# A change to a kernel

A Trainium2 kernel in raw Bass. Each change is traced through the code before it is run; then its result is given, and at the end why.

## The inputs

The reference program's inputs, by name, type and shape:

~~~text
x: float32 [4, 256, 256]
ctx_1024: float32 [4, 256, 128]
g_xattn: float32 [1]
g_ffn: float32 [1]
L0_xattn_in_proj_w: float32 [256, 128]
L0_xattn_conv_w: float32 [256, 4]
L0_xattn_conv_b: float32 [256]
L0_xattn_x_proj_w: float32 [40, 256]
L0_xattn_dt_proj_w: float32 [256, 8]
L0_xattn_dt_proj_b: float32 [256]
L0_xattn_A_log: float32 [256, 16]
L0_xattn_D: float32 [256]
L0_ffn_w_gate: float32 [1024, 256]
L0_ffn_w_up: float32 [1024, 256]
L0_ffn_w_down: float32 [256, 1024]
~~~

## The kernel

This version passes the check below. Parts that the changes do not touch are left out, as marked.

~~~python
import math
from contextlib import ExitStack
import concourse.bass as bass
from concourse import mybir
F32 = mybir.dt.float32
BF16 = mybir.dt.bfloat16
ALU = mybir.AluOpType
ACT = mybir.ActivationFunctionType
AX = mybir.AxisListType
P = 128
B, L, E = 4, 256, 256
DM, DS, DR, DC = 128, 16, 8, 4
I = 1024
HALF = E // P
LC = L // P
NI = I // P
NB = 2
STEPS = DS // NB
DVE_DRIVES = 2
AHEAD = 4
RING = 4
STATES = 3
LN_EPS = 1e-5
Q_EPS = 1e-5
QB = 128.0
MAGIC = 1.5 * 2.0 ** 23
FOLDS = NI.bit_length() - 1
DVE_COLS = 88
DT0 = 96
class Chain:
    def __init__(self, sem, per_batch):
        self.sem, self.per_batch = sem, per_batch
    def begin(self, eng, batch):
        self.eng, self.base, self.count = eng, batch * self.per_batch, 0
        return self
    def __call__(self, ins):
        self.count += 1
        ins.then_inc(self.sem, 1)
        self.eng.wait_ge(self.sem, self.base + self.count)
    def end(self):
        assert self.count == self.per_batch, (self.count, self.per_batch)
def gated_ssm_ffn(nc, x, ctx_1024, g_xattn, g_ffn, in_proj_w, conv_w, conv_b, x_proj_w, dt_proj_w, dt_proj_b,
                  A_log, D, w_gate, w_up, w_down, ident, hadamard, out):
    stack = ExitStack()
    with stack:
        def sb(name, shape, dt=F32):
            return stack.enter_context(nc.sbuf_tensor(name, shape, dt))
        def sem(name):
            return stack.enter_context(nc.semaphore(name))
# ... lines 50 to 80 left out
        mr1 = sb("mr1", [P, B * LC])
        zn = sb("zn", [P, HALF, L])
        sz = sb("sz", [P, HALF, L])
        szT = sb("szT", [P, LC, E])
        conv = sb("conv", [P, HALF, L])
# ... lines 86 to 99 left out
        BT = sb("BT", [P, 2, LC, DS])
# ... lines 101 to 141 left out
        BC, GP, UP = (stack.enter_context(nc.psum_tensor(n, [P, 2 * 512], F32)) for n in ("BC", "GP", "UP"))
        PB, PC = BC[:, 0:512], BC[:, 512:1024]
        PY = stack.enter_context(nc.psum_tensor("PY", [P, 512], F32))
        yg = PY[:].rearrange("p (c e) -> p c e", c=LC)
        X = stack.enter_context(nc.psum_tensor("X", [P, 512], F32))[:]
# ... lines 147 to 194 left out
        def front_bank(n):
            return bank4 if n < 2 else X
        def BT_part(n):
            return (X if n == 0 else front_bank(n))[:, L:L + LC * DS]
        def duT_bank(n):
            return bank4 if n == 1 else X
        def dt_bank(n):
            return bank5 if n < 2 else X
        def gateT_bank(k):
            return bank6 if k == 0 else X
        def tokens_bank(f):
            return bank6 if f == 0 else X
        def drive_bank(h):
            return (PB, bank7)[h]
        def ffn_bank(f, t):
            return (GP, UP)[t] if f == B - 1 else GP
        def transform_bank(f, t):
            if f < B - 2:
                return GP
            return BC if (f, t) in ((B - 2, 1), (B - 1, 0)) else UP
        def q2_bank(f, t):
            if f < B - 2:
                return bank6
            return X if (f, t) == (B - 1, 1) else PY[:]
        def drives_before(m):
            return m - DVE_DRIVES
        def du_of(n, eng, ops):
            if n >= 2:
                eng.wait_ge(pe_duT, n - 1)
            eng.wait_ge(delta_ready, n + 1)
            ops.tensor_tensor(du[:, n % 2], delta[:, n % 2], u[:, n % 3], ALU.mult).then_inc(du_ready, 1)
# ... lines 226 to 278 left out
        def _(pe):
# ... lines 280 to 303 left out
            def first_in_proj():
                pe.wait_ge(dve_setup, 2)
                for h in range(HALF):
                    last = nc.tensor.matmul(bank4[:, L * h:L * (h + 1)], inw0T[:, P * h:P * (h + 1)], ctxT[:, 0, :],
                                            start=True, stop=True)
                last.then_inc(pe_xin, 1)
# ... lines 310 to 341 left out
            def B_T(n):
                for c in range(LC):
                    for h in range(HALF):
                        last = nc.tensor.matmul(BT_part(n)[:, DS * c:DS * (c + 1)], u[:, n % 3, h, P * c:P * (c + 1)],
                                                xpwT[:, h, 0:DS], start=(h == 0), stop=(h == HALF - 1))
                return last
            def du_T(n):
                pe.wait_ge(du_ready, n + 1)
                if n == 0:
                    pe.wait_ge(act_BT, 1)
                elif n == 1:
                    pe.wait_ge(dve_split, 2)
                    pe.wait_ge(act_high0, 2)
                    pe.wait_ge(act_BT, 2)
                elif n == 2:
                    pe.wait_ge(act_conv, 2)
                else:
                    pe.wait_ge(act_qT, 2)
                for h in range(HALF):
                    for c in range(LC):
                        last = nc.tensor.transpose(duT_bank(n)[:, E * c + P * h:E * c + P * (h + 1)],
                                                   du[:, n % 2, h, P * c:P * (c + 1)], id32[:])
                last.then_inc(pe_duT, 1)
            def C_rows(m):
                b, j = divmod(m, STEPS)
                pe.wait_ge(dve_split, b + 1)
                pe.wait_ge(act_high0, b + 1)
                if m >= 1:
                    pe.wait_ge(dve_prod, m)
                else:
                    pe.wait_ge(act_setup, 4)
                for n in range(NB):
                    last = nc.tensor.matmul(PC[:, L * n:L * (n + 1)], row_pick(DS + NB * j + n), bc3[:, b, :],
                                            start=True, stop=True)
                last.then_inc(pe_C, 1)
            def row_pick(r):
                return sel[:, r:r + 1].to_broadcast([3 * 2 * DS, P])
            def accumulate(g):
                b, j = divmod(g, STEPS)
                pe.wait_ge(dve_prod, g + 1)
                if j == 0 and b >= 1:
                    pe.wait_ge(dve_x2, b)
                for h in range(HALF):
                    for n in range(NB):
                        for c in range(LC):
                            last = nc.tensor.matmul(PY[:, E * c + P * h:E * c + P * (h + 1)],
                                                    prod[:, g % RING, h, n, P * c:P * (c + 1)], id32[:],
                                                    is_transpose=True, start=(j == 0 and h == n == c == 0), stop=False,
                                                    skip_group_check=True)
                last.then_inc(pe_acc, 1)
                if j == STEPS - 1:
                    pe.wait_ge(pool_diag, 1)
                    for h in range(HALF):
                        for c in range(LC):
                            last = nc.tensor.matmul(PY[:, E * c + P * h:E * c + P * (h + 1)],
                                                    u[:, b % 3, h, P * c:P * (c + 1)], diag[:, h],
                                                    start=False, stop=(h == HALF - 1 and c == LC - 1),
                                                    skip_group_check=True)
                    last.then_inc(pe_y, 1)
            def in_proj(n, h):
                if h > 0:
                    pass
                elif n == 1:
                    pe.wait_ge(act_setup, 4)
                    pe.wait_ge(dve_split, n)
                    pe.wait_ge(act_high0, n)
                    pe.wait_ge(act_dtlo, n)
                elif n == 2:
                    pe.wait_ge(act_duT, 1)
                else:
                    pe.wait_ge(act_szT, n - 1)
                for d in range(DC):
                    last = nc.tensor.matmul(front_bank(n)[:, L * h + d:L * (h + 1)],
                                            inwT[:, DC - 1 - d, P * h:P * (h + 1)], ctxT[:, n, 0:L - d],
                                            start=(d == 0), stop=(d == DC - 1))
                if h == HALF - 1:
                    last.then_inc(pe_xin, 1)
            def x_dbl(n):
                pe.wait_ge(act_u, n + 1)
                if n == 0:
                    pe.wait_ge(act_setup, 1)
                if n >= 2:
                    pe.wait_ge(act_conv, n - 1)
                if n == 3:
                    pe.wait_ge(act_duT, n)
                for h in range(HALF):
                    last = nc.tensor.matmul(front_bank(n)[0:DT0 + DR, 0:L], xpwT[:, h, :], u[:, n % 3, h, :],
                                            start=(h == 0), stop=(h == HALF - 1))
                if n >= 1:
                    last = B_T(n)
                last.then_inc(pe_xdbl, 1)
# ... lines 433 to 446 left out
            def gate_T(k):
# ... lines 448 to 455 left out
                for h in range(HALF):
                    for c in range(LC):
                        last = nc.tensor.transpose(gateT_bank(k)[:, E * c + P * h:E * c + P * (h + 1)],
                                                   sz[:, h, P * c:P * (c + 1)], id32[:])
                last.then_inc(pe_szT, 1)
            def tokens_T(f):
                pe.wait_ge(dve_q, f + 1)
                if f == 0:
                    pe.wait_ge(dve_wT, 6)
                elif f + 1 < B:
                    pe.wait_ge(act_szT, f + 2)
                else:
                    pe.wait_ge(act_szT, B)
                    pe.wait_ge(act_qT, B - 1)
                for c in range(LC):
                    for h in range(HALF):
                        last = nc.tensor.transpose(tokens_bank(f).bitcast(BF16)[:, L * h + P * c:L * h + P * (c + 1)],
                                                   q[:, c, P * h:P * (h + 1)], id16[:])
                last.then_inc(pe_qT, 1)
            def gate(f, t):
                if f < B - 1:
                    pe.wait_ge(act_qT, f + 1)
                else:
                    pe.wait_ge(dve_qT, 1)
                if f == 0 and t == 0:
                    pe.wait_ge(dve_wT, 6)
                    pe.wait_ge(act_duT, 2)
                elif f < B - 1 and t == 0:
                    pe.wait_ge(act_tq, LC * f)
                elif f < B - 1:
                    pe.wait_ge(act_sg, LC * f + 1)
                elif t == 0:
                    pe.wait_ge(act_tp, LC * f)
                else:
                    pe.wait_ge(act_tq, LC * f - 1)
                tokens_by(f, t, wgT, pe_gate)
            def up(f, t):
                if f == B - 1:
                    pe.wait_ge(act_sg, LC * f + t + 1)
                elif t == 0:
                    pe.wait_ge(act_sg, LC * f + 2)
                else:
                    pe.wait_ge(dve_mul, LC * f + 1)
                tokens_by(f, t, wuT, pe_up)
# ... lines 500 to 506 left out
            def inter_T(f, t):
                if f < B - 1:
                    pe.wait_ge(pool_fold, LC * f + t + 1)
                else:
                    pe.wait_ge(dve_fold, FOLDS * (t + 1))
                    pe.wait_ge(pool_fold_last, FOLDS * (t + 1))
                if t == 1:
                    pe.wait_ge(act_tp, LC * f + 1)
                    if f < B - 2:
                        pe.wait_ge(act_tq, LC * f + 1)
                elif f < B - 1:
                    pe.wait_ge(dve_mul, LC * f + 2)
                for a in range(NI):
                    last = nc.tensor.transpose(GP[:, P * a:P * (a + 1)], fold[:, t, P * a:P * (a + 1)], id32[:])
                last.then_inc(pe_tp, 1)
            def hadamard_mm(f, t):
                pe.wait_ge(act_tp, LC * f + t + 1)
                if f == t == 0:
                    pe.wait_ge(ld_had, 16)
                if f == B - 2:
                    pe.wait_ge(dve_scan, HALF * B * STEPS)
                    if t == 0:
                        pe.wait_ge(dve_out, LC * (B - 2))
                    else:
                        pe.wait_ge(dve_prod, B * STEPS)
                elif (f, t) == (B - 1, 0):
                    pe.wait_ge(act_tq, LC * f)
                elif f == B - 1:
                    pe.wait_ge(dve_mul, LC * f + 2)
                dst = transform_bank(f, t)
                for a in range(NI):
                    last = nc.tensor.matmul(dst[:, P * a:P * (a + 1)], hT[:, t, a, :], had[:], start=True, stop=True)
                last.then_inc(pe_h, 1)
            def q2_T(f, t):
                pe.wait_ge(dve_q2, LC * f + t + 1)
                if f < B - 2:
                    if f + t > 0:
                        pe.wait_ge(dve_out, LC * f + t)
                    else:
                        pe.wait_ge(act_qT, 1)
                elif (f, t) == (B - 2, 0):
                    pe.wait_ge(dve_x2, B)
                elif (f, t) != (B - 1, 1):
                    pe.wait_ge(dve_out, LC * f + t)
                else:
                    pe.wait_ge(dve_qT, 1)
                for a in range(NI):
                    last = nc.tensor.transpose(q2_bank(f, t).bitcast(BF16)[:, P * a:P * (a + 1)],
                                               q2[:, t, P * a:P * (a + 1)], id16[:])
                last.then_inc(pe_q2T, 1)
            def down(f, t):
                if f < B - 2:
                    pe.wait_ge(act_q2T, LC * f + t + 1)
                else:
                    pe.wait_ge(dve_q2T, LC * (f - B + 2) + t + 1)
                for a in range(NI):
                    last = nc.tensor.matmul(q2_bank(f, t)[:, 0:E], q2T[:, t, a, :], wdT[:, a, :],
                                            start=(a == 0), stop=(a == NI - 1))
                last.then_inc(pe_dn, 1)
            def weight_sum():
                pe.wait_ge(wabs_done, 3)
                pe.wait_ge(act_szT, 1)
                nc.tensor.matmul(bank6[:, 0:3], onesf[:], wsum[:], start=True, stop=True).then_inc(pe_wsum, 1)
            def weight_T(i):
                m, part = divmod(i, 2)
                pe.wait_ge(dve_wq, m + 1)
                if i == 0:
                    pe.wait_ge(dve_winv, 1)
                if i >= 2:
                    pe.wait_ge(dve_wT, i - 1)
                if i == 1:
                    pe.wait_ge(act_spread, 2)
                bk = (bank6 if i % 2 == 0 else bank5).bitcast(BF16)
                for k in range(8):
                    if m < 2:
                        blk = wq[:, m].rearrange("p (a h c) -> p h a c", a=NI, h=HALF)[:, part, k, :]
                    else:
                        a, oh = 4 * part + k // 2, k % 2
                        blk = wq[:, m].rearrange("p (o a c) -> p o a c", o=HALF, a=NI)[:, oh, a, :]
                    last = nc.tensor.transpose(bk[:, P * k:P * (k + 1)], blk, id16[:])
                last.then_inc(pe_wT, 1)
            setup()
            first_in_proj()
            setup_weights()
            pe.wait_ge(dve_consts, 1)
            x_dbl(0)
            dt_proj(0)
            B_rows(0)
            B_T(0).then_inc(pe_BT, 1)
            setup_late()
            B_rows(1)
            in_proj(1, 0)
            du_T(0)
            in_proj(1, 1)
            C_rows(0)
            x_dbl(1)
            for k in range(B):
                p, f, n = k - 2, k - 1, k + 2
                old, new, front = p >= 0, f >= 0, n < B
                for s in range(STEPS):
                    g = STEPS * k + s
                    if DVE_DRIVES <= g + 2 < B * STEPS:
                        drive_rows(g + 2, 0)
                        drive_rows(g + 2, 1)
                    if s == 3:
                        if new:
                            tokens_T(f)
                    if g + 1 < B * STEPS:
                        C_rows(g + 1)
                    accumulate(g)
                    if s == 0:
                        if k == 0:
                            dt_proj(1)
                            gate_T(0)
                        if 1 <= k < B - 1:
                            dt_proj(k + 1)
                        if old:
                            hadamard_mm(p, 0)
                    if s == 1:
                        if k == 0:
                            weight_sum()
                        if k >= 1:
                            gate_T(k)
                        if old:
                            inter_T(p, 1)
                    if s == 2:
                        if old:
                            q2_T(p, 0)
                        if front:
                            in_proj(n, 0)
                        if old:
                            hadamard_mm(p, 1)
                    if s == 3:
                        if k == 0:
                            du_T(1)
                        if old:
                            down(p, 0)
                        if new:
                            gate(f, 0)
                        if front:
                            in_proj(n, 1)
                        if new:
                            gate(f, 1)
                    if s == 4:
                        if k == 0:
                            weight_T(0)
                            weight_T(1)
                        if 1 <= k < B - 1:
                            du_T(k + 1)
                        if new:
                            up(f, 0)
                        if old:
                            q2_T(p, 1)
                    if s == 5:
                        if k == 0:
                            weight_T(2)
                            weight_T(3)
                        if new:
                            up(f, 1)
                        if old:
                            down(p, 1)
                    if s == 6:
                        if k == 0:
                            weight_T(4)
                            weight_T(5)
                        if front:
                            x_dbl(n)
                    if s == 7:
                        if new:
                            inter_T(f, 0)
            p, f = B - 2, B - 1
            hadamard_mm(p, 0)
            inter_T(p, 1)
            tokens_T(f)
            hadamard_mm(p, 1)
            gate(f, 0)
            q2_T(p, 0)
            gate(f, 1)
            up(f, 0)
            up(f, 1)
            down(p, 0)
            inter_T(f, 0)
            hadamard_mm(f, 0)
            q2_T(p, 1)
            inter_T(f, 1)
            down(p, 1)
            hadamard_mm(f, 1)
            q2_T(f, 0)
            q2_T(f, 1)
            down(f, 0)
            down(f, 1)
        @block.scalar
        def _(act):
            def setup_loads():
                act.dma_start(id32[:], ident).then_inc(ld_consts, 16)
                act.dma_start(cw[:], conv_w.rearrange("(h p) k -> p h k", p=P)).then_inc(ld_taps, 16)
                act.dma_start(gates[:, 0:1], g_xattn.partition_broadcast(P)).then_inc(ld_gate, 16)
                act.dma_start(gates[:, 1:2], g_ffn.partition_broadcast(P)).then_inc(ld_gate, 16)
                act.dma_start(alog[:], A_log.rearrange("(h p) n -> p h n", p=P)).then_inc(ld_gate, 16)
            def copy_B(m):
                act.wait_ge(pe_B, m + 1)
                nc.scalar.copy(Bs[:, m], PB.rearrange("p (n l) -> p n l", n=NB)).then_inc(act_B, 1)
            def decays(m):
                b, j = divmod(m, STEPS)
                act.wait_ge(delta_ready, b + 1)
                if m >= RING:
                    act.wait_ge(dve_scan, HALF * (m - RING + 1))
                for h in range(HALF):
                    for n in range(NB):
                        last = nc.scalar.activation(decay[:, m % RING, h, n, 1:L], delta[:, b % 2, h, 1:L], ACT.Exp,
                                                    bias=zero_c[:], scale=aneg[:, h, NB * j + n:NB * j + n + 1])
                last.then_inc(act_decay, 1)
            def copy_BT(n):
                if n == 0:
                    act.wait_ge(pe_BT, 1)
                else:
                    act.wait_ge(pe_xdbl, n + 1)
                if n >= 2:
                    act.wait_ge(pool_drive, drives_before(STEPS * (n - 1)))
                nc.scalar.copy(BT[:, n % 2], BT_part(n).rearrange("p (c k) -> p c k", c=LC)).then_inc(act_BT, 1)
            def copy_duT(n):
                act.wait_ge(pe_duT, n + 1)
                if n >= 2:
                    act.wait_ge(pool_drive, drives_before(STEPS * (n - 1)))
                nc.scalar.copy(duT[:, n % 2], duT_bank(n).rearrange("p (c e) -> p c e", c=LC)).then_inc(act_duT, 1)
            def conv_out(n):
                act.wait_ge(pe_xin, n + 1)
                act.wait_ge(act_u, n)
                for h in range(HALF):
                    last = nc.scalar.activation(conv[:, h, :], X[:, L * h:L * (h + 1)], ACT.Identity, bias=cb[:, h:h + 1])
                last.then_inc(act_conv, 1)
            def silu_u(n):
                if n == 1:
                    act.wait_ge(pe_xin, n + 1)
                    for h in range(HALF):
                        last = nc.scalar.activation(u[:, n, h], bank4[:, L * h:L * (h + 1)], ACT.Silu, bias=cb[:, h:h + 1])
                    last.then_inc(act_u, 1)
                else:
                    act.wait_ge(act_conv, n - 1)
                    if n >= 3:
                        act.wait_ge(du_ready, n - 2)
                        act.wait_ge(pe_y, n - 2)
                    nc.scalar.activation(u[:, n % 3], conv[:], ACT.Silu, bias=zero_c[:]).then_inc(act_u, 1)
            def silu_z(n):
                act.wait_ge(pool_zn, n + 1)
                if n >= 1:
                    act.wait_ge(pe_szT, n)
                nc.scalar.activation(sz[:], zn[:], ACT.Silu, bias=zero_c[:]).then_inc(act_sz, 1)
            def high_pieces(n):
                act.wait_ge(pe_xdbl, n + 1)
                if n >= 1:
                    act.wait_ge(dve_split, n)
                nc.scalar.copy(high[:], front_bank(n)[0:2 * 2 * DS, 0:L]).then_inc(act_high, 1)
                nc.scalar.copy(bc3[4 * DS:6 * DS, n], front_bank(n)[4 * DS:6 * DS, 0:L]).then_inc(act_high0, 1)
            def dt_rows(n):
                act.wait_ge(pe_xdbl, n + 1)
                nc.scalar.copy(dtlo[DT0:DT0 + DR, :], front_bank(n)[DT0:DT0 + DR, 0:L]).then_inc(act_dtlo, 1)
            def softplus(n):
                link = act_sp_link.begin(act, n)
                act.wait_ge(pe_draw, n + 1)
                if n >= 1:
                    act.wait_ge(delta_ready, n)
                for h in range(HALF):
                    v = dt_bank(n)[:, L * h:L * (h + 1)]
                    nc.scalar.activation(spr[:, h], v, ACT.Relu, bias=dtb[:, h:h + 1])
                    last = nc.scalar.activation(spa[:, h], v, ACT.Abs, bias=dtb[:, h:h + 1])
                last.then_inc(act_spread, 1)
                act.wait_ge(act_spread, n + 1)
                link(nc.scalar.activation(spe[:], spa[:], ACT.Exp, bias=zero_c[:], scale=-1.0))
                nc.scalar.activation(spl[:], spe[:], ACT.Ln, bias=one_c[:]).then_inc(act_sp, 1)
                link.end()
            def gate_out(k):
                act.wait_ge(pe_szT, k + 1)
                if k >= 1:
                    act.wait_ge(dve_x2, k)
                nc.scalar.activation(szT[:], gateT_bank(k).rearrange("p (c e) -> p c e", c=LC), ACT.Copy,
                                     scale=tg[:, 0:1]).then_inc(act_szT, 1)
# ... lines 784 to 795 left out
            def scale_tokens(f):
                act.wait_ge(dve_ainv, f + 1)
                for c in range(LC):
                    last = nc.scalar.activation(xn[:, c], xn[:, c], ACT.Identity, bias=magic_c[:], scale=ainv[:, c:c + 1])
                last.then_inc(act_xr, 1)
            def silu_gate(f, t):
                act.wait_ge(pe_gate, LC * f + t + 1)
                act.wait_ge(dve_gs, f + 1)
                nc.scalar.activation(sg[:, t], ffn_bank(f, t)[:], ACT.Silu, bias=zero_c[:], scale=gs[:, t:t + 1]).then_inc(act_sg, 1)
            def inter_out(f, t):
                act.wait_ge(pe_tp, LC * f + t + 1)
                nc.scalar.copy(hT[:, t].rearrange("p a c -> p (a c)"), GP[:]).then_inc(act_tp, 1)
# ... lines 808 to 813 left out
            def tokens_out_early(f):
                act.wait_ge(pe_qT, f + 1)
                nc.scalar.copy(qT[:], tokens_bank(f).bitcast(BF16)[:, 0:HALF * L].rearrange("p (h l) -> p h l", h=HALF)
                               ).then_inc(act_qT, 1)
            def q2_out_early(f, t):
                act.wait_ge(pe_q2T, LC * f + t + 1)
                nc.scalar.copy(q2T[:, t], q2_bank(f, t).bitcast(BF16).rearrange("p (a c) -> p a c", a=NI)
                               ).then_inc(act_q2T, 1)
            def for_silu():
                nc.scalar.preload_act_table_set("silu_and_others")
            def for_exp():
                nc.scalar.preload_act_table_set("natural_log_exp_and_others")
# ... lines 826 to 878 left out
            for k in range(B):
                p, f, n = k - 2, k - 1, k + 2
                old, new, front = p >= 0, f >= 0, n < B
                for s in range(STEPS):
                    g = STEPS * k + s
                    if s == 1:
                        if k == 0:
                            softplus(1)
                            gate_out(0)
                        if new:
                            rstd2(f)
                        if old:
                            quant_down(p, 0)
                        if new:
                            second_norm(f)
                    if s == 2:
                        if new:
                            scale_tokens(f)
                    if s == 3:
                        if new:
                            tokens_out_early(f)
                        if old:
# ... lines 901 to 907 left out
                    if s == 7:
                        if front:
                            dt_rows(n)
                            copy_BT(n)
                            high_pieces(n)
                    if g + AHEAD < B * STEPS:
                        decays(g + AHEAD)
                    if s == 0:
                        if 1 <= k < B - 1:
                            softplus(k + 1)
                    if s == 1:
                        if old:
                            inter_out(p, 1)
                        if k >= 1:
                            gate_out(k)
                    if s == 2:
                        if old:
                            q2_out_early(p, 0)
                    if s == 3:
                        if new or k + 1 < B:
                            for_silu()
                        if new:
                            silu_gate(f, 0)
                        if front:
                            conv_out(n)
                            silu_u(n)
                        if k + 1 < B:
                            silu_z(k + 1)
                        if new:
                            silu_gate(f, 1)
                        for_exp()
                    if s == 4:
                        if 1 <= k < B - 1:
                            copy_duT(k + 1)
                    if s == 7:
                        if new:
                            inter_out(f, 0)
            p, f = B - 2, B - 1
            rstd2(f)
            for_silu()
            second_norm(f)
            scale_tokens(f)
            inter_out(p, 1)
            quant_down(p, 0)
            silu_gate(f, 0)
            quant_down(p, 1)
            silu_gate(f, 1)
            inter_out(f, 0)
            inter_out(f, 1)
            quant_down(f, 0)
            quant_down(f, 1)
        @block.gpsimd
        def _(pool):
            def drives(m):
                b, j = divmod(m, STEPS)
                pool.wait_ge(act_BT, b + 1)
                pool.wait_ge(act_duT, b + 1)
                if m >= RING + DVE_DRIVES:
                    pool.wait_ge(pe_drive, HALF * drives_before(m - RING + 1))
                for c in range(LC):
                    for n in range(NB):
                        last = nc.gpsimd.tensor_scalar(driveT[:, m % RING, c, n], duT[:, b % 2, c],
                                                       BT[:, b % 2, c, NB * j + n:NB * j + n + 1], 1.0, ALU.mult, ALU.mult)
                last.then_inc(pool_drive, 1)
            def norm_z(n):
                pool.wait_ge(dve_r1, 1)
                if n >= 1:
                    pool.wait_ge(act_sz, n)
                for h in range(HALF):
                    i = HALF * n + h
                    last = nc.gpsimd.tensor_scalar(zn[:, h], xs[:, n, h], r1[:, i:i + 1], mr1[:, i:i + 1],
                                                   ALU.mult, ALU.add)
                last.then_inc(pool_zn, 1)
            def fold_tile(f, t, stage):
                if stage == 0:
                    pool.wait_ge(dve_mul, LC * f + t + 1)
                else:
                    pool.wait_ge(pool_stage, (FOLDS - 1) * (LC * f + t) + stage)
                src, dst = ((inter, fold), (fold, inter))[stage % 2]
                done = pool_stage if stage + 1 < FOLDS else pool_fold
                gap = NI >> (stage + 1)
                src, dst = (v[:, t].rearrange("p (g s w) -> p g s w", s=2, w=gap * P) for v in (src, dst))
                nc.gpsimd.tensor_tensor(dst[:, :, 0, :], src[:, :, 0, :], src[:, :, 1, :], ALU.add)
                nc.gpsimd.tensor_tensor(dst[:, :, 1, :], src[:, :, 0, :], src[:, :, 1, :], ALU.subtract).then_inc(done, 1)
            def weight_scale(m):
                pool.wait_ge(dve_winv, 1)
                pool.wait_ge(ld_w[m], 16)
                nc.gpsimd.tensor_scalar(wnat[:, m], wnat[:, m], winv[:, m:m + 1], MAGIC, ALU.mult, ALU.add
                                        ).then_inc(pool_wt, 1)
            nc.gpsimd.memset(dtw[:], 0.0).then_inc(zeroed, 1)
            nc.gpsimd.memset(zero_c[:], 0.0)
            nc.gpsimd.memset(one_c[:], 1.0)
            nc.gpsimd.memset(eps_c[:], LN_EPS)
            nc.gpsimd.memset(onesf[:], 1.0)
            nc.gpsimd.memset(magic_c[:], MAGIC).then_inc(consts, 1)
            for r in range(RING):
                last = nc.gpsimd.memset(decay[:, r, :, :, 0:1], 0.0)
            last.then_inc(decay_zeroed, 1)
            pool.wait_ge(ld_consts, 16)
            pool.wait_ge(ld_conv, 16 * 2)
            for h in range(HALF):
                last = nc.gpsimd.tensor_scalar(diag[:, h], id32[:], dskip[:, h:h + 1], 1.0, ALU.mult, ALU.mult)
            last.then_inc(pool_diag, 1)
            drives(DVE_DRIVES)
            norm_z(0)
            for m in range(DVE_DRIVES + 1, AHEAD):
                drives(m)
            for k in range(B):
                p, f, n = k - 2, k - 1, k + 2
                old, new, front = p >= 0, f >= 0, n < B
                for s in range(STEPS):
                    g = STEPS * k + s
                    if s == 2:
                        if 1 <= k < B - 1:
                            softplus_tail(k + 1, pool, nc.gpsimd, pool_front_link, 1)
                    if s == 3:
                        if 1 <= k < B - 1:
                            softplus_tail(k + 1, pool, nc.gpsimd, pool_front_link, 2)
                    if g + AHEAD < B * STEPS:
                        drives(g + AHEAD)
                    if s == 1:
                        if k == 0:
                            pool_front_link.begin(pool, 0)
                            for part in range(3):
                                softplus_tail(1, pool, nc.gpsimd, pool_front_link, part)
                        if 1 <= k < B - 1:
                            pool_front_link.begin(pool, k)
                            softplus_tail(k + 1, pool, nc.gpsimd, pool_front_link, 0)
                    if s == 2:
                        if k == 0:
                            weight_scale(0)
                        if k + 1 < B:
                            norm_z(k + 1)
                    if s == 3:
                        if k == 0:
                            weight_scale(1)
                            weight_scale(2)
                    if s == 5:
                        if new:
                            fold_tile(f, 0, 0)
                            fold_tile(f, 0, 1)
                            fold_tile(f, 0, 2)
                    if s == 6:
                        if new:
                            fold_tile(f, 1, 0)
                            fold_tile(f, 1, 1)
                    if s == 7:
                        if new:
                            fold_tile(f, 1, 2)
            p, f = B - 2, B - 1
            fold_last(0, pool, nc.gpsimd, slice(DVE_COLS, P), pool_fold_last)
            fold_last(1, pool, nc.gpsimd, slice(DVE_COLS, P), pool_fold_last)
        @block.vector
        def _(dve):
            once = [0]
            def link_once(ins):
                once[0] += 1
                ins.then_inc(dve_once, 1)
                dve.wait_ge(dve_once, once[0])
            def newton(link, r, v, tmp):
                link(nc.vector.scalar_tensor_tensor(out=tmp, in0=r, scalar=-0.5, in1=v, op0=ALU.mult, op1=ALU.mult))
                link(nc.vector.tensor_tensor(tmp, tmp, r, ALU.mult))
                return nc.vector.scalar_tensor_tensor(out=r, in0=tmp, scalar=1.5, in1=r, op0=ALU.add, op1=ALU.mult)
            def scan(g, h):
                dve.wait_ge(act_decay, g + 1)
                if g < DVE_DRIVES:
                    dve.wait_ge(dve_drive, g + 1)
                    force = drive[:, g, h].rearrange("p n l -> p (n l)")
                else:
                    dve.wait_ge(pe_drive, HALF * drives_before(g) + h + 1)
                    force = drive_bank(h)
                if g >= STATES:
                    dve.wait_ge(dve_prod, g - STATES + 1)
                nc.vector.tensor_tensor_scan(
                    state[:, g % STATES, h].rearrange("p n l -> p (n l)"), decay[:, g % RING, h].rearrange("p n l -> p (n l)"),
                    force, 0.0, ALU.mult, ALU.add).then_inc(dve_scan, 1)
            def first_conv():
                for d in range(1, DC):
                    for h in range(HALF):
                        if d == 1:
                            dve.wait_ge(act_tap, 1)
                        else:
                            dve.wait_ge(dve_conv, HALF * (d - 2) + h + 1)
                        nc.vector.scalar_tensor_tensor(out=conv[:, h, d:L], in0=bank4[:, L * h:L * (h + 1) - d],
                                                       scalar=cw[:, h, DC - 1 - d:DC - d], in1=conv[:, h, d:L],
                                                       op0=ALU.mult, op1=ALU.add).then_inc(dve_conv, 1)
            def delta_on_vector(n):
                link = dve_front_link.begin(dve, n)
                dve.wait_ge(act_sp, n + 1)
                link(nc.vector.tensor_scalar(spm[:], spe[:], 1.0, None, ALU.add))
                link(nc.vector.scalar_tensor_tensor(out=spm[:], in0=spm[:], scalar=-1.0, in1=spe[:],
                                                    op0=ALU.add, op1=ALU.subtract))
                link(nc.vector.tensor_tensor(spl[:], spl[:], spm[:], ALU.subtract))
                nc.vector.tensor_tensor(delta[:, n], spl[:], spr[:], ALU.add).then_inc(delta_ready, 1)
                du_of(n, dve, nc.vector)
                link.end()
            def first_drive(m):
                dve.wait_ge(act_B, m + 1)
                dve.wait_ge(du_ready, 1)
                for h in range(HALF):
                    last = nc.vector.tensor_tensor(drive[:, m, h], du[:, 0, h, :].unsqueeze(1).to_broadcast([P, NB, L]),
                                                   Bs[:, m], ALU.mult)
                last.then_inc(dve_drive, 1)
            def times_C(g):
                dve.wait_ge(dve_scan, HALF * (g + 1))
                dve.wait_ge(pe_C, g + 1)
                if g >= RING:
                    dve.wait_ge(pe_acc, g - RING + 1)
                nc.vector.tensor_tensor(
                    prod[:, g % RING].rearrange("p h n l -> p h (n l)"),
                    state[:, g % STATES].rearrange("p h n l -> p h (n l)"),
                    PC.unsqueeze(1).to_broadcast([P, HALF, NB * L]), ALU.mult).then_inc(dve_prod, 1)
# ... lines 1120 to 1129 left out
            def residual(f):
                dve.wait_ge(pe_y, f + 1)
                dve.wait_ge(act_szT, f + 1)
                nc.vector.tensor_tensor(yg, yg, szT[:], ALU.mult).then_inc(dve_yg, 1)
                dve.wait_ge(dve_yg, f + 1)
                nc.vector.tensor_tensor(x2[:, f % 2], yg, xs[:, f], ALU.add).then_inc(dve_x2, 1)
# ... lines 1136 to 1173 left out
            def round_tokens(f):
                dve.wait_ge(act_xr, f + 1)
                nc.vector.tensor_scalar(q[:], xn[:], MAGIC + QB - 1, MAGIC, ALU.min, ALU.subtract).then_inc(dve_q, 1)
            def tokens_out(f):
                dve.wait_ge(pe_qT, f + 1)
                nc.vector.tensor_scalar(qT[:], X.bitcast(BF16)[:, 0:HALF * L].rearrange("p (h l) -> p h l", h=HALF),
                                        -QB, None, ALU.max).then_inc(dve_qT, 1)
            def gate_times_up(f, t):
                dve.wait_ge(act_sg, LC * f + t + 1)
                dve.wait_ge(pe_up, LC * f + t + 1)
                dve.wait_ge(dve_gs, f + 1)
                nc.vector.scalar_tensor_tensor(out=inter[:, t], in0=ffn_bank(f, t)[:], scalar=us[:, t:t + 1], in1=sg[:, t],
                                               op0=ALU.mult, op1=ALU.mult).then_inc(dve_mul, 1)
            def absmax2(f, t):
                link = dve_sc_link.begin(dve, LC * f + t)
                dve.wait_ge(pe_h, LC * f + t + 1)
                a = am2[:, t:t + 1]
                link(nc.vector.tensor_reduce(a, transform_bank(f, t)[:], AX.X, ALU.max, apply_absolute_value=True))
                link(nc.vector.tensor_scalar(a, a, Q_EPS, 1.0 / QB, ALU.max, ALU.mult))
                nc.vector.reciprocal(sc2[:, t:t + 1], a).then_inc(dve_sc, 1)
                nc.vector.tensor_scalar(dq2[:, t:t + 1], a, wdn[:], None, ALU.mult).then_inc(dve_dq, 1)
                link.end()
            def round_down(f, t):
                dve.wait_ge(act_tq, LC * f + t + 1)
                nc.vector.tensor_scalar(q2[:, t], tq, MAGIC + QB - 1, MAGIC, ALU.min, ALU.subtract).then_inc(dve_q2, 1)
            def q2_out(f, t):
                dve.wait_ge(pe_q2T, LC * f + t + 1)
                nc.vector.tensor_scalar(q2T[:, t], q2_bank(f, t).bitcast(BF16).rearrange("p (a c) -> p a c", a=NI),
                                        -QB, None, ALU.max).then_inc(dve_q2T, 1)
            def result(f, t):
                dve.wait_ge(pe_dn, LC * f + t + 1)
                dve.wait_ge(dve_dq, LC * f + t + 1)
                if f >= 1:
                    dve.wait_ge(stored[t], 16 * f)
                nc.vector.scalar_tensor_tensor(out=ot[:, t], in0=q2_bank(f, t)[:, 0:E], scalar=dq2[:, t:t + 1],
                                               in1=x2[:, f % 2, t], op0=ALU.mult, op1=ALU.add).then_inc(dve_out, 1)
            def weight_abs(m):
                dve.wait_ge(ld_w[m], 16)
                nc.vector.tensor_reduce(wsum[:, m:m + 1], wnat[:, m], AX.X, ALU.add,
                                        apply_absolute_value=True).then_inc(wabs_done, 1)
            def weight_means():
                dve.wait_ge(pe_wsum, 1)
                dve.wait_ge(act_gate, 1)
                link_once(nc.vector.tensor_scalar(wmean[:], bank6[:, 0:3], 1.0 / (2 * P * I), Q_EPS, ALU.mult, ALU.max))
                nc.vector.tensor_tensor(wdn[:], wmean[:, 2:3], tg[:, 1:2], ALU.mult)
                nc.vector.reciprocal(winv[:], wmean[:]).then_inc(dve_winv, 1)
            def weight_round(m):
                dve.wait_ge(pool_wt, m + 1)
                nc.vector.tensor_scalar(wq[:, m], wnat[:, m], MAGIC + 1.0, MAGIC, ALU.min, ALU.subtract).then_inc(dve_wq, 1)
            def weight_out(i):
                dve.wait_ge(pe_wT, i + 1)
                nc.vector.tensor_scalar(wT[:].rearrange("p m n -> p (m n)")[:, I * i:I * (i + 1)],
                                        (bank6 if i % 2 == 0 else bank5).bitcast(BF16), -1.0, None, ALU.max
                                        ).then_inc(dve_wT, 1)
            def first_norm():
                dve.wait_ge(ld_x, 16)
                for i in range(B * LC):
                    last = nc.vector.bn_stats(st1[:, i], xs[:, i // LC, i % LC])
                link_once(last)
                for i in range(B * LC):
                    last = nc.vector.bn_aggr(mv1[:, i], st1[:, i])
                last.then_inc(dve_stat1, 1)
                dve.wait_ge(dve_stat1, 1)
                dve.wait_ge(act_setup, 3)
                nc.vector.tensor_copy(mean1, mv1[:, :, 0])
                link_once(nc.vector.tensor_scalar(ve1, mv1[:, :, 1], LN_EPS, None, ALU.add))
            dve.wait_ge(ld_consts, 16)
            nc.vector.tensor_copy(id16[:], id32[:])
            for i in range(3):
                k = slice(2 * DS * i, 2 * DS * (i + 1))
                last = nc.vector.tensor_copy(sel[k, :], id32[k, k])
            last.then_inc(dve_consts, 1)
            dve.wait_ge(pe_setup, 1)
            nc.vector.tensor_copy(ctxT[:, 0], bank4[:, 0:L]).then_inc(dve_setup, 1)
            dve.wait_ge(pe_setup, 2)
            nc.vector.tensor_copy(inw0T, bank5[:, 0:E]).then_inc(dve_setup, 1)
            dve.wait_ge(ld_inw, 16)
            dve.wait_ge(ld_taps, 16)
            for k in range(DC):
                for h in range(HALF):
                    last = nc.vector.tensor_scalar(inwk[:, k, h], inw[:, h], cw[:, h, k:k + 1], None, ALU.mult)
                if k % 2 == 1:
                    last.then_inc(dve_inwk, 1)
            first_conv()
            weight_abs(0)
            split(0)
            dve.wait_ge(act_gate, 2)
            nc.vector.tensor_scalar(aneg[:], aneg[:], -1.0, None, ALU.mult).then_inc(dve_aneg, 1)
            first_norm()
            delta_on_vector(0)
            first_drive(0)
            scan(0, 0)
            scan(0, 1)
            first_drive(1)
            dve.wait_ge(act_r1, 2)
            link_once(newton(link_once, r1[:], ve1, nt1))
            nc.vector.scalar_tensor_tensor(out=mr1[:], in0=mean1, scalar=-1.0, in1=r1[:],
                                           op0=ALU.mult, op1=ALU.mult).then_inc(dve_r1, 1)
            weight_abs(1)
            for k in range(B):
                p, f, n = k - 2, k - 1, k + 2
                old, new, front = p >= 0, f >= 0, n < B
                for s in range(STEPS):
                    g = STEPS * k + s
                    if s == 1:
                        if k == 0:
                            split(1)
                    if s == 2:
                        if old:
                            round_down(p, 0)
                    if s == 3:
                        if new:
                            round_tokens(f)
                    if s == 4:
                        if old:
                            round_down(p, 1)
                    if s == 5:
                        if k == 0:
                            weight_round(1)
                    if s == 6:
                        if k == 0:
                            weight_round(2)
                    if g + 1 < B * STEPS:
                        scan(g + 1, 0)
                        scan(g + 1, 1)
                    times_C(g)
                    if s == 1:
                        if old:
                            absmax2(p, 0)
                        if new:
                            second_rstd(f, dve_ln_link)
                    if s == 2:
                        if k == 0:
                            weight_means()
                        if new:
                            token_scale(f, dve_ln_link)
                    if s == 3:
                        if old:
                            absmax2(p, 1)
                    if s == 4:
                        if k == 0:
                            weight_round(0)
                        if old:
                            result(p, 0)
                    if s == 5:
                        if k == 0:
                            weight_out(0)
                            weight_out(1)
                        if new:
                            gate_times_up(f, 0)
                    if s == 6:
                        if k == 0:
                            weight_out(2)
                            weight_out(3)
                        if new:
                            gate_times_up(f, 1)
                        if old:
                            result(p, 1)
                    if s == 7:
                        if k == 0:
                            weight_out(4)
                            weight_out(5)
                    if s == 0:
                        if new:
                            residual(f)
                            stats2(f, dve_ln_link.begin(dve, f))
                        if 1 <= k < B - 1:
                            split(k + 1)
                        if k == 0:
                            weight_abs(2)
            p, f = B - 2, B - 1
            residual(f)
            stats2(f, dve_ln_link.begin(dve, f))
            second_rstd(f, dve_ln_link)
            token_scale(f, dve_ln_link)
            round_tokens(f)
            absmax2(p, 0)
            round_down(p, 0)
            tokens_out(f)
            absmax2(p, 1)
            q2_out(p, 0)
            gate_times_up(f, 0)
            fold_last(0, dve, nc.vector, slice(0, DVE_COLS), dve_fold)
            gate_times_up(f, 1)
            result(p, 0)
            round_down(p, 1)
            fold_last(1, dve, nc.vector, slice(0, DVE_COLS), dve_fold)
            q2_out(p, 1)
            absmax2(f, 0)
            result(p, 1)
            round_down(f, 0)
            absmax2(f, 1)
            q2_out(f, 0)
            round_down(f, 1)
            q2_out(f, 1)
            result(f, 0)
            result(f, 1)
def tiles(t):
    return t.rearrange("b l n -> (b l) n").rearrange("(c p) n -> p c n", p=P)
_INS = ['x', 'ctx_1024', 'g_xattn', 'g_ffn', 'L0_xattn_in_proj_w', 'L0_xattn_conv_w', 'L0_xattn_conv_b',
        'L0_xattn_x_proj_w', 'L0_xattn_dt_proj_w', 'L0_xattn_dt_proj_b', 'L0_xattn_A_log', 'L0_xattn_D',
        'L0_ffn_w_gate', 'L0_ffn_w_up', 'L0_ffn_w_down']
def _constants():
    import numpy as np
    h = np.ones((1, 1), np.float32)
    while h.shape[0] < P:
        h = np.block([[h, h], [h, -h]])
    return {"ident": np.eye(P, dtype=np.float32), "hadamard": (h / math.sqrt(I)).astype(np.float32)}
def kernel(**inputs):
    import numpy as np
    import concourse.bacc as bacc
    from concourse.bass_utils import run_bass_kernel_spmd
    nc = bacc.Bacc("TRN2", target_bir_lowering=False, num_devices=1)
    arrays, args = {}, []
    for name, a in [(n, np.ascontiguousarray(inputs[n])) for n in _INS] + list(_constants().items()):
        arrays[f"in_{name}_dram"] = a
        args.append(nc.dram_tensor(f"in_{name}_dram", a.shape, mybir.dt.from_np(a.dtype), kind="ExternalInput").ap())
    out = nc.dram_tensor("out_0_dram", (B, L, E), F32, kind="ExternalOutput").ap()
    gated_ssm_ffn(nc, *args, out)
    return run_bass_kernel_spmd(nc, [arrays], core_ids=[0]).results[0]["out_0_dram"]
~~~

## The check

Each version is built for the chip and then run in the instruction-level simulator with its race detector on. The run must end, and the outputs must be finite and agree with the reference within bounds. A version can fail by a data race, a semaphore race, a deadlock, NaN or inf, wrong values, a read of memory that it has not written, or a refusal by the build. The simulator fills memory that was never written with NaN and refuses most reads of bytes that still belong to an earlier tile.

## Change 1, to the kernel above

~~~diff
--- before.py
+++ after.py
@@ -1010,6 +1010,7 @@
             last.then_inc(pool_diag, 1)
             drives(DVE_DRIVES)
             norm_z(0)
+            nc.gpsimd.scalar_tensor_tensor(out=zn[:,0],in0=sz[:,0],scalar=1.0,in1=sz[:,1],op0=ALU.mult,op1=ALU.mult)
             for m in range(DVE_DRIVES + 1, AHEAD):
                 drives(m)
             for k in range(B):
@@ -1296,7 +1297,6 @@
                     if g + 1 < B * STEPS:
                         scan(g + 1, 0)
                         scan(g + 1, 1)
-                    times_C(g)
                     if s == 1:
                         if old:
                             absmax2(p, 0)
@@ -1333,6 +1333,7 @@
                         if k == 0:
                             weight_out(4)
                             weight_out(5)
+                    times_C(g)
                     if s == 0:
                         if new:
                             residual(f)
~~~

### Trace

1. Hunk 1 adds, on gpsimd after `norm_z(0)`, a `scalar_tensor_tensor` that reads `sz[:,0]` and `sz[:,1]` and writes `zn[:,0]`, each [P, L] F32 in SBUF, with no wait and no increment. Hunk 2 removes `times_C(g)` from directly after the scans in the vector loop. Hunk 3 puts `times_C(g)` after the s == 7 block and before the second s == 0 block. It touches `prod`, `state`, PC, `dve_prod`, `pe_C` and `pe_acc`.

2. Operands of hunk 1: `zn` and `sz` are `sb("zn", [P, HALF, L])` and `sb("sz", [P, HALF, L])`, so the shapes agree and nothing is in PSUM. The Trainium skill does not say whether GpSimd refuses this op. The printed gpsimd lines use only `tensor_scalar`, `tensor_tensor` and `memset`, so legality stays open.

3. Who writes `sz` before the new read? The printed writer is `silu_z(n)`: `act.wait_ge(pool_zn, n + 1)`, then `nc.scalar.activation(sz[:], zn[:], ACT.Silu, ...)` with `act_sz`. For n = 0 it needs pool_zn >= 1, which comes from the last instruction of `norm_z(0)`, immediately before the new one on the same queue. The call of `silu_z(0)` lies in lines left out; the loop's calls are `silu_z(k + 1)`, so n = 1 onward.

4. Does anything make gpsimd wait for act_sz >= 1 before the new op? `norm_z(0)` waits only `dve_r1, 1`; its act_sz wait is under `if n >= 1`. The new line has no wait. The next act_sz wait is in `norm_z(1)`, at k = 0, s == 2, much later. So nothing holds the read of `sz` until `silu_z(0)` has written it.

5. Timing: pool_zn reaches 1 when the second tensor_scalar of `norm_z(0)` completes. Gpsimd may dispatch the added instruction at once, while act has yet to see pool_zn and run an activation of 512 elements per partition. The read of `sz` therefore starts before `sz` is complete, and in all likelihood before its first byte is written. That is either an unordered read and write of `sz`, or a read of memory never written (NaN in the simulator).

6. The write side: the new op writes `zn[:,0]`, while `silu_z(0)` reads `zn[:]` after pool_zn >= 1. That increment precedes the new write, so it does not cover it. Read by act and write by gpsimd on `zn[:,0]` are unordered: a second conflict. If the write lands first, the gate of batch 0 is made of garbage.

7. Same-engine neighbour: `norm_z(0)` wrote `zn[:,0]` too, without a wait between. Each core serves its own 16 partitions, so the skill's warning about different cores does not bite here, yet it gives no licence either. This is secondary to step 6.

8. Hunks 2 and 3, deadlock question. In iteration g the vector queue now runs the blocks for s == 1 to 7 before `times_C(g)`. Which of those need dve_prod >= g + 1? At k = 0, s = 2, g = 2: `weight_means` waits `pe_wsum, 1`. PE runs `weight_sum()` at s == 1 after `accumulate(1)`, which waits dve_prod >= 2, met by times_C(1). That is fine.

9. At s = 5, g = 5: `weight_out(0)` waits pe_wT >= 1. `weight_T(0)` is issued at PE s == 4, after `accumulate(4)`, which needs dve_prod >= 5; times_C(4) has run in the prior iteration. `weight_T(1)` waits `act_spread, 2`, unrelated to g = 5. At s = 6, `weight_out(2)` needs `weight_T(2)` from PE s == 5, after `accumulate(5)`, dve_prod >= 6. That was done at g = 5. At s = 7 `weight_out(4)` needs PE s == 6, dve_prod >= 7, likewise done.

10. Middle trip k = 2: `absmax2(0, 0)` at s = 1 (g = 17) needs `hadamard_mm(0, 0)` at PE s == 0, behind accumulate(16): dve_prod >= 17, met by times_C(16). `absmax2(0, 1)` at s = 3 needs hadamard_mm(p, 1) of PE s == 2, and `result(0, 0)` at s = 4 needs `down(p, 0)` of PE s == 3. `gate_times_up(1, 0)` at s = 5 needs `up(f, 0)` of PE s == 4, and `result(0, 1)` at s = 6 needs PE s == 5. Each needs only the previous trip's product. `second_rstd` and `token_scale` are left out.

11. `residual(f)` waits `pe_y, f + 1`, from accumulate(8f + 7), and still follows times_C at s == 0. Scan g + 1 waits dve_prod >= g - 1, unaffected. Last trip g = 31: times_C(31) runs before the tail. `times_C` keeps its own waits, so the move only delays it.

12. Weighing: the move looks harmless. The added gpsimd op carries the fault, on every schedule: no edge orders it with `silu_z(0)` over `zn[:,0]`, nor over `sz`. A never-written read of `sz` is the rival symptom, with a build refusal of the op on that engine behind it. With the race detector on, the forecast is a data race on `zn`/`sz` between gpsimd and scalar.

Verdict before the run: it fails with a data race (chance of passing: 3 in 100).

### Result

The version was refused by the build.

~~~text
ValueError: I-2087: Engine Pool is invalid for TensorScalarPtr instruction. Must be DVE. A scalar_tensor_tensor runs only on the Vector engine (DVE), and the compiler refuses the program. Use nc.vector.scalar_tensor_tensor
  line 1393, in kernel: gated_ssm_ffn(nc, *args, out)
  line 959, in gated_ssm_ffn: @block.gpsimd
  line 1013, in _: nc.gpsimd.scalar_tensor_tensor(out=zn[:,0],in0=sz[:,0],scalar=1.0,in1=sz[:,1],op0=ALU.mult,op1=ALU.mult)
~~~

## Trying a fix

The message says that line 1013, `nc.gpsimd.scalar_tensor_tensor(...)`, becomes a TensorScalarPtr instruction, which Pool may not run. Hunk 1 added that line; no other printed gpsimd line uses the op. Its scalar is 1.0 and both ops are multiplies, so `tensor_tensor` with `ALU.mult` gives the same product on Pool, as `fold_tile` shows for that op. Renaming alone would expose the conflicts of steps 4 and 6: `silu_z(0)` still has to read `zn` and write `sz`. Its increment, `act_sz` at 1, orders both. `norm_z(1)` later overwrites `zn[:,0]`, so perhaps the product needs its own completion wait before that write. A new semaphore supplies it without shifting an existing count, and keeps the product at its place on gpsimd.

~~~diff
--- before.py
+++ after.py
@@ -48,4 +48,5 @@
         def sem(name):
             return stack.enter_context(nc.semaphore(name))
+        pool_zprod = sem("pool_zprod")
         xs = sb("xs", [P, B, LC, E])
         ctxs = sb("ctxs", [P, B, LC, DM])
@@ -1011,5 +1012,7 @@
             drives(DVE_DRIVES)
             norm_z(0)
-            nc.gpsimd.scalar_tensor_tensor(out=zn[:,0],in0=sz[:,0],scalar=1.0,in1=sz[:,1],op0=ALU.mult,op1=ALU.mult)
+            pool.wait_ge(act_sz, 1)
+            nc.gpsimd.tensor_tensor(zn[:, 0], sz[:, 0], sz[:, 1], ALU.mult).then_inc(pool_zprod, 1)
+            pool.wait_ge(pool_zprod, 1)
             for m in range(DVE_DRIVES + 1, AHEAD):
                 drives(m)
~~~

Pool now runs an op it already uses, after `silu_z(0)` has finished with `zn` and filled `sz`; `norm_z(1)` replaces the product before `silu_z(1)` reads it. The new risk is a deadlock, since `drives(3)` now waits for act. The call of `silu_z(0)` is left out, but likely precedes act's loop, because `gate_out(0)` needs its result, and `drives(2)` is already issued. One more semaphore is taken. The moved `times_C` appears free of a cycle, so a pass is likely. Chance of passing: 86 in 100.

The patched version passed the check.

The run confirms that Pool accepts `tensor_tensor` here and that the waits bring neither a race nor a deadlock; the patched version was not run on a chip. The patch cures the refusal and keeps the product and the moved `times_C(g)`; `drives(3)` now stands behind the wait on `act_sz`. "needs its own completion wait" is not proven: at k = 0, s == 1 Pool already waits, through `pool_front_link`, for later instructions of its own, before `norm_z(1)` at s == 2. The place of `silu_z(0)` was a guess at left-out lines.

## Why change 1 failed

An op has to be one that its engine accepts, and the build decides this instruction by instruction; the rule comes from its message. Shapes, memories and semaphore order play no part in this refusal. Before the change every printed `scalar_tensor_tensor` was an `nc.vector` call, which protected these lines. The refusal falls while the program is being built, so no access to `zn` or `sz` was simulated.

On a chip. The build refuses this version, so no program exists and nothing reaches a chip.

The trace in hindsight. Step 2 asked the right question and left it: "so legality stays open". Step 12 then put "a build refusal of the op on that engine behind it", below a race. That ranking is wrong whatever the odds of the race, because a refusal by the build comes before any simulated access. The printed code gave a sign, not proof: `newton`, `first_conv`, `delta_on_vector`, `gate_times_up`, `result` and the `mr1` line all issue the op as `nc.vector`, and no printed gpsimd line issues it.

The missing waits of steps 4 to 6 are read correctly from the code, but no run showed a race from them. The patched version adds the wait on `act_sz`, so its pass does not test them.

Step 1 places `times_C(g)` before "the second s == 0 block". The vector loop has only one `if s == 0:` block, the one with `residual(f)`, and the call now stands directly before it; the error does not bear on the verdict.

Steps 8 to 11 find no deadlock from the later `times_C(g)`, and their counts hold. The patched version keeps that move and passed, which agrees with them; the move alone was not run.

To carry over. When a change adds an instruction on gpsimd, settle first whether the build accepts that op on that engine, and rank a refusal ahead of any race. A `scalar_tensor_tensor` belongs on `nc.vector`.
